# Warm-keeping filler matmuls in the recurrence gaps: a schedule-derived set of projecting steps, and top-up of partly filled windows

A Trainium2 kernel in raw Bass, reviewed for correctness before it was run.

## The reference

~~~python
import numpy as np
import jax
import jax.numpy as jnp
def _softmax(x, axis=-1):
    return jax.nn.softmax(x, axis=axis)
def _gelu(x):
    return jax.nn.gelu(x, approximate=True)
def _silu(x):
    return jax.nn.silu(x)
def _sigmoid(x):
    return jax.nn.sigmoid(x)
def _layernorm(x, axis=-1, eps=1e-05):
    m = jnp.mean(x, axis=axis, keepdims=True)
    v = jnp.var(x, axis=axis, keepdims=True)
    return (x - m) / jnp.sqrt(v + eps)
def _scatter_add(tgt, idx, src, axis=0):
    return tgt.at[idx].add(src)
def _segment_sum(src, seg, n):
    return jax.ops.segment_sum(src, seg, n)
kernel_name = 'mk_cond_resid_d2_seqx_r4_eb20ec'
def setup_inputs(seed: int=0):
    np.random.seed(seed)
    _w = jnp.asarray
    def _rec_inputs():
        import jax
        import jax.numpy as jnp
        _rk = jax.random.key(seed)
        x = -0.0001538 + 1 * jax.random.normal(jax.random.fold_in(_rk, 1), (2, 1024, 256), jnp.float32)
        _lenS = 1024 - jax.random.randint(jax.random.fold_in(_rk, 7), (2,), 0, max(1, 1024 // 4) + 1, jnp.int32)
        _lenS2 = 1024 - jax.random.randint(jax.random.fold_in(_rk, 8), (2,), 0, max(1, 1024 // 4) + 1, jnp.int32)
        cond_1024 = 0.00782532 + 1.00527 * jax.random.normal(jax.random.fold_in(_rk, 11), (2, 256), jnp.float32)
        return (x, cond_1024)
    x, cond_1024 = _rec_inputs()
    def _L0_cond_setup():
        import jax, jax.numpy as jnp
        import numpy as np
        NUM_EXPERTS = 4
        TOP_K = 2
        key = jax.random.key(seed)
        ks = jax.random.split(key, 16)
        B, L, D, E, H = (8, 192, 256, NUM_EXPERTS, 1024)
        s = 0.02
        return {'context_c': jax.random.normal(ks[0], (B, L, D), jnp.float32), 'time_cond': jax.random.normal(ks[1], (B, D), jnp.float32), 'gate_w': jax.random.normal(ks[2], (3 * D, E), jnp.float32) * s, 'gate_b': jnp.zeros((E,), jnp.float32), 'time_w': jax.random.normal(ks[3], (D, 2 * E), jnp.float32) * s, 'time_b': jnp.zeros((2 * E,), jnp.float32), 'ew1': jax.random.normal(ks[4], (E, D, H), jnp.float32) * s, 'eb1': jnp.zeros((E, H), jnp.float32), 'ew2': jax.random.normal(ks[5], (E, H, D), jnp.float32) * s, 'eb2': jnp.zeros((E, D), jnp.float32), 'sw1': jax.random.normal(ks[6], (D, H), jnp.float32) * s, 'sb1': jnp.zeros((H,), jnp.float32), 'sw2': jax.random.normal(ks[7], (H, D), jnp.float32) * s, 'sb2': jnp.zeros((D,), jnp.float32)}
    _L0_cond_all = _L0_cond_setup()
    _L0_cond_in = {k: v for k, v in _L0_cond_all.items() if k in ('gate_w', 'gate_b', 'time_w', 'time_b', 'ew1', 'eb1', 'ew2', 'eb2', 'sw1', 'sb1', 'sw2', 'sb2')}
    del _L0_cond_all
    def _L1_cond_setup():
        import jax, jax.numpy as jnp
        import numpy as np
        B, T, D_IN, V_IN, E = (64, 128, 256, 256, 256)
        key = jax.random.key(seed)
        ks = jax.random.split(key, 16)
        s = 0.01
        return {'video': jax.random.normal(ks[0], (B, V_IN), jnp.float32), 'seq': jax.random.normal(ks[1], (B, T, D_IN), jnp.float32), 'W_z': jax.random.normal(ks[2], (D_IN, E), jnp.float32) * s, 'U_z': jax.random.normal(ks[3], (E, E), jnp.float32) * s, 'C_z': jax.random.normal(ks[4], (V_IN, E), jnp.float32) * s, 'b_z': jnp.zeros((E,), jnp.float32), 'W_r': jax.random.normal(ks[5], (D_IN, E), jnp.float32) * s, 'U_r': jax.random.normal(ks[6], (E, E), jnp.float32) * s, 'C_r': jax.random.normal(ks[7], (V_IN, E), jnp.float32) * s, 'b_r': jnp.zeros((E,), jnp.float32), 'W': jax.random.normal(ks[8], (D_IN, E), jnp.float32) * s, 'U': jax.random.normal(ks[9], (E, E), jnp.float32) * s, 'C': jax.random.normal(ks[10], (V_IN, E), jnp.float32) * s, 'b': jnp.zeros((E,), jnp.float32)}
    _L1_cond_all = _L1_cond_setup()
    _L1_cond_in = {k: v for k, v in _L1_cond_all.items() if k in ('W_z', 'U_z', 'C_z', 'b_z', 'W_r', 'U_r', 'C_r', 'b_r', 'W', 'U', 'C', 'b')}
    del _L1_cond_all
    return {'x': x, 'cond_1024': cond_1024, 'L0_cond_gate_w': _L0_cond_in['gate_w'], 'L0_cond_gate_b': _L0_cond_in['gate_b'], 'L0_cond_time_w': _L0_cond_in['time_w'], 'L0_cond_time_b': _L0_cond_in['time_b'], 'L0_cond_ew1': _L0_cond_in['ew1'], 'L0_cond_eb1': _L0_cond_in['eb1'], 'L0_cond_ew2': _L0_cond_in['ew2'], 'L0_cond_eb2': _L0_cond_in['eb2'], 'L0_cond_sw1': _L0_cond_in['sw1'], 'L0_cond_sb1': _L0_cond_in['sb1'], 'L0_cond_sw2': _L0_cond_in['sw2'], 'L0_cond_sb2': _L0_cond_in['sb2'], 'L1_cond_W_z': _L1_cond_in['W_z'], 'L1_cond_U_z': _L1_cond_in['U_z'], 'L1_cond_C_z': _L1_cond_in['C_z'], 'L1_cond_b_z': _L1_cond_in['b_z'], 'L1_cond_W_r': _L1_cond_in['W_r'], 'L1_cond_U_r': _L1_cond_in['U_r'], 'L1_cond_C_r': _L1_cond_in['C_r'], 'L1_cond_b_r': _L1_cond_in['b_r'], 'L1_cond_W': _L1_cond_in['W'], 'L1_cond_U': _L1_cond_in['U'], 'L1_cond_C': _L1_cond_in['C'], 'L1_cond_b': _L1_cond_in['b']}
def reference(x, cond_1024, L0_cond_gate_w, L0_cond_gate_b, L0_cond_time_w, L0_cond_time_b, L0_cond_ew1, L0_cond_eb1, L0_cond_ew2, L0_cond_eb2, L0_cond_sw1, L0_cond_sb1, L0_cond_sw2, L0_cond_sb2, L1_cond_W_z, L1_cond_U_z, L1_cond_C_z, L1_cond_b_z, L1_cond_W_r, L1_cond_U_r, L1_cond_C_r, L1_cond_b_r, L1_cond_W, L1_cond_U, L1_cond_C, L1_cond_b):
    import jax
    import jax.numpy as jnp
    def _L0_cond_ref(context_c, time_cond, gate_w, gate_b, time_w, time_b, ew1, eb1, ew2, eb2, sw1, sb1, sw2, sb2):
        import jax, jax.numpy as jnp
        import numpy as np
        NUM_EXPERTS = 4
        TOP_K = 2
        B, L, D = context_c.shape
        E, K = (NUM_EXPERTS, TOP_K)
        L_head = L_wrist = L // 3
        head = context_c[:, :L_head]
        wrist = context_c[:, L_head:L_head + L_wrist]
        proprio = context_c[:, L_head + L_wrist:]
        full_agg = context_c.mean(axis=1)
        hp_agg = jnp.concatenate([head, proprio], axis=1).mean(axis=1)
        wp_agg = jnp.concatenate([wrist, proprio], axis=1).mean(axis=1)
        gate_in = jnp.concatenate([full_agg, hp_agg, wp_agg], axis=-1)
        gate_logits = gate_in @ gate_w + gate_b
        mod = jax.nn.silu(time_cond) @ time_w + time_b
        scale, shift = jnp.split(mod, 2, axis=-1)
        gate_logits = gate_logits * (1.0 + scale) + shift
        gate_scores = jax.nn.softmax(gate_logits, axis=-1)
        topk_w, topk_i = jax.lax.top_k(gate_scores, K)
        topk_w = topk_w / (topk_w.sum(axis=-1, keepdims=True) + 1e-08)
        onehot = (topk_i[..., None] == jnp.arange(E)[None, None, :]).astype(context_c.dtype)
        w_be = jnp.sum(topk_w[..., None] * onehot, axis=1)
        mask = np.ones((E, L), dtype=np.float32)
        mask[1, L_head:L_head + L_wrist] = 0.0
        mask[2, :L_head] = 0.0
        mask = jnp.asarray(mask)
        out = jnp.zeros_like(context_c)
        for e in range(E):
            h = jax.nn.gelu(context_c @ ew1[e] + eb1[e], approximate=True)
            y = h @ ew2[e] + eb2[e]
            out = out + w_be[:, e][:, None, None] * mask[e][None, :, None] * y
        shared = jax.nn.gelu(context_c @ sw1 + sb1, approximate=True) @ sw2 + sb2
        return out + shared
    def _L1_cond_ref(video, seq, W_z, U_z, C_z, b_z, W_r, U_r, C_r, b_r, W, U, C, b):
        import jax, jax.numpy as jnp
        import numpy as np
        B, T, D_IN, V_IN, E = (64, 128, 256, 256, 256)
        vz = video @ C_z + b_z
        vr = video @ C_r + b_r
        vh = video @ C + b
        xz = jnp.einsum('btd,de->bte', seq, W_z)
        xr = jnp.einsum('btd,de->bte', seq, W_r)
        xh = jnp.einsum('btd,de->bte', seq, W)
        def step(h, xs):
            xzt, xrt, xht = xs
            z = jax.nn.sigmoid(xzt + h @ U_z + vz)
            r = jax.nn.sigmoid(xrt + h @ U_r + vr)
            hh = jnp.tanh(xht + r * h @ U + vh)
            h_new = (1.0 - z) * h + z * hh
            return (h_new, h_new)
        h0 = jnp.zeros((seq.shape[0], U.shape[0]), seq.dtype)
        xs = (jnp.swapaxes(xz, 0, 1), jnp.swapaxes(xr, 0, 1), jnp.swapaxes(xh, 0, 1))
        _, out_t = jax.lax.scan(step, h0, xs)
        return jnp.swapaxes(out_t, 0, 1)
    x = x + _L0_cond_ref(x, cond_1024, L0_cond_gate_w, L0_cond_gate_b, L0_cond_time_w, L0_cond_time_b, L0_cond_ew1, L0_cond_eb1, L0_cond_ew2, L0_cond_eb2, L0_cond_sw1, L0_cond_sb1, L0_cond_sw2, L0_cond_sb2)
    x = x + _L1_cond_ref(cond_1024, x, L1_cond_W_z, L1_cond_U_z, L1_cond_C_z, L1_cond_b_z, L1_cond_W_r, L1_cond_U_r, L1_cond_C_r, L1_cond_b_r, L1_cond_W, L1_cond_U, L1_cond_C, L1_cond_b)
    return x
_drawn_inputs = setup_inputs
def setup_inputs(seed=0):
    import zlib
    import numpy as np
    out = dict(_drawn_inputs(seed))
    spreads = {'L0_cond_gate_b': (0.0, 2.0),
     'L0_cond_time_b': (0.0, 0.8),
     'L0_cond_eb1': (0.0, 0.371),
     'L0_cond_eb2': (0.0, 0.1),
     'L0_cond_sb1': (0.0, 0.1),
     'L0_cond_sb2': (0.0, 0.1),
     'L1_cond_b_z': (0.0, 2.0),
     'L1_cond_b_r': (0.0, 2.0),
     'L1_cond_b': (0.0, 0.1)}
    factors = {'L0_cond_gate_w': 64.0,
     'L1_cond_W_z': 7.171,
     'L1_cond_U_z': 43.974,
     'L1_cond_C_z': 8.0,
     'L1_cond_W_r': 23.462,
     'L1_cond_U_r': 64.0,
     'L1_cond_C_r': 27.024,
     'L1_cond_U': 4.077,
     'L0_cond_time_w': 5.751}
    for name, (base, spread) in spreads.items():
        noise = np.random.default_rng([zlib.crc32(name.encode()), seed]).standard_normal(out[name].shape)
        drawn = base * np.exp(spread * noise) if base else spread * noise
        out[name] = jnp.asarray(drawn.astype(out[name].dtype))
    for name, factor in factors.items():
        out[name] = (out[name] * factor).astype(out[name].dtype)
    return out
~~~

## The kernel before

This version passed the check below.

Parts that the change does not touch are left out, as marked.

~~~python
from contextlib import ExitStack
import numpy as np
import concourse.bass as bass
from concourse import mybir
ALU = mybir.AluOpType
ACT = mybir.ActivationFunctionType
AX = mybir.AxisListType
F32 = mybir.dt.float32
F16 = mybir.dt.float16
BF16 = mybir.dt.bfloat16
I32 = mybir.dt.int32
P = 128
GATES = 3
R, Z, C = range(GATES)
STEPS = 16
GAIN = 2.0 ** 12
FP16_MAX = 65504.0
ROUND = 2 * STEPS
TC = 64
LAG = 4
HEAD = 13
FILL = 56
H_FILL = 20
IDLE_FILL = (256, 512)
def moe_gru_kernel(nc, x, cond, gate_w, gate_b, time_w, time_b, ew1, eb1, ew2, eb2, sw1, sb1, sw2, sb2,
                   w_z, u_z, c_z, b_z, w_r, u_r, c_r, b_r, w_h, u_h, c_h, b_h, branch_mask, out):
    B, T, D = x.shape
    E, _, H = ew1.shape
    BR = E + 1
    KC = D // P
    XB = T // P
    XCOLS = P * B
    CH = T // TC
    COLS = TC * B
    BODIES = TC // STEPS
    HT = H // P
    SC = STEPS * B
    ST = KC * B
    THIRD = T // 3
    HIDDEN_FROM = {1: (THIRD, 2 * THIRD), 2: (0, THIRD)}
    EXPERTS = [[e for e in range(BR) if e not in HIDDEN_FROM or
                f * TC < HIDDEN_FROM[e][0] or (f + 1) * TC > HIDDEN_FROM[e][1]] for f in range(CH)]
    TILES = [len(present) * HT for present in EXPERTS]
    BASE = [sum(TILES[:f]) for f in range(CH + 1)]
    SCALED = [n - HT for n in TILES]
    SCALED_BASE = [sum(SCALED[:f]) for f in range(CH)]
    FIRST_CHUNK = {e: min(f for f in range(CH) if e in EXPERTS[f]) for e in range(BR)}
    assert KC == 2 and B == 2 and D == 2 * P and BODIES % 2 == 0 and HT % LAG == 0
    w_in = [w_r, w_z, w_h]
    u_in = [u_r, u_z, u_h]
    c_in = [c_r, c_z, c_h]
    b_in = [b_r, b_z, b_h]
    UP, DOWN, PROJECT, BIAS = "up", "down", "project", "bias"
    WIDTH = {UP: KC, DOWN: KC, PROJECT: KC * KC, BIAS: KC}
    def pair(f, i):
        made = [(DOWN, f, i - LAG)] if i >= LAG else []
        if i < TILES[f]:
            return made + [(UP, f, i)]
        return made + ([(UP, f + 1, i - TILES[f])] if f + 1 < CH else [])
    def side_work(c):
        f = c + 1
        work = [item for i in range(HEAD if c >= 0 else 0, TILES[f] + LAG) for item in pair(f, i)]
        later = [pair(f + 1, i) if f + 1 < CH else [] for i in range(LAG, HEAD)]
        work += [(PROJECT, f, R)] + ([(BIAS, f + 1, 0)] if f + 1 < CH else []) + later[0]
        work += [(PROJECT, f, Z)] + later[1] + later[2] + [(PROJECT, f, C)]
        return work + [item for some in later[3:] for item in some]
    UNITS, GELUS, RESIDUALS, PIECES, FIRST_SPLIT = {}, {}, {}, {}, {}
    for c in range(CH - 1):
        needed = sum(WIDTH[kind] for kind, f, i in side_work(c))
        sparse = next(every for every in (2, 3, 4, 8) if 3 * TC - TC // every >= needed + 10)
        slots = [(c * TC + s, window) for s in range(TC)
                 for window in ((0, 1) if s % sparse == sparse - 1 else (0, 1, 1))]
        for kind, f, i in side_work(c):
            if kind == PROJECT:
                earliest = last[0] + 3 if i == R else after + KC
                while slots[0] < (earliest, 0):
                    slots.pop(0)
            for unit in range(WIDTH[kind]):
                at = slots.pop(0)
                UNITS.setdefault(at, []).append((kind, f, i, unit))
            if kind == UP:
                GELUS.setdefault(at[0] + at[1], []).append((f, i))
            if (kind, i) == (DOWN, TILES[f] - 1):
                last = at
                for k in range(KC):
                    RESIDUALS[at[0] + 1 + k] = (f, k)
            if kind == PROJECT:
                after = at[0] + at[1]
                for m in range(KC):
                    PIECES[after + m] = [(f, i, m, b) for b in range(B)]
                FIRST_SPLIT[after + KC] = f
    FIRST_SPLIT = {max(step for step, g in FIRST_SPLIT.items() if g == f): f for f in range(1, CH)}
    ROW_B1, ROW_BG, ROW_COND = 0, BR * HT, BR * HT + GATES * KC
    ROWS = ROW_COND + B * KC
    ctx = ExitStack()
    with ctx:
        def sb(name, shape, dt=F32):
            return ctx.enter_context(nc.sbuf_tensor(name, shape, dt))
        def pb(name):
            return ctx.enter_context(nc.psum_tensor(name, [P, 512], F32))
        def sem(name):
            return ctx.enter_context(nc.semaphore(name))
        x_rows = sb("x_rows", [P, XB, B, D])
        feat = sb("feat", [P, KC, T * B])
        gate_scale = sb("gate_scale", [P, 2, T * B])
        expert_w = sb("expert_w", [P, BR, B])
        branch_rows = sb("branch_rows", [BR, T * B])
        branch_w = sb("branch_w", [BR, B])
        mask_rows = sb("mask_rows", [BR, T])
        bias2_rows = sb("bias2_rows", [BR, D])
        up_w = sb("up_w", [P, BR, KC, H])
        down_w = sb("down_w", [P, BR, HT, D])
        hidden = sb("hidden", [P, LAG, COLS])
        small_rows = sb("small_rows", [P, P])
        small_cols = sb("small_cols", [P, ROWS])
        wx = sb("wx", [P, GATES, KC, D])
        uf = sb("uf", [P, GATES, KC, D])
        cf = sb("cf", [P, GATES, KC, D])
        u_high = sb("u_high", [P, GATES, KC, D], F16)
        u_mid = sb("u_mid", [P, GATES, KC, D], F16)
        gate_bias = sb("gate_bias", [P, GATES, KC, B])
        xpart = sb("xpart", [P, 2, GATES * KC, COLS])
        xrest = sb("xrest", [P, GATES * KC, SC])
        xsplit = sb("xsplit", [P, 3, GATES * KC, SC], BF16)
        h_hist = sb("h_hist", [P, ROUND, 2 * ST])
        h_true = sb("h_true", [P, KC, SC])
        out_feat = sb("out_feat", [P, KC, SC])
        out_rows = sb("out_rows", [SC, D])
        ident = sb("ident", [P, P])
        ident16 = sb("ident16", [P, P], BF16)
        ones = sb("ones", [P, P])
        gate_w_sb = sb("gate_w_sb", [P, 3, KC, E])
        time_w_sb = sb("time_w_sb", [P, KC, 2 * E])
        bias_row = sb("bias_row", [1, 3 * E])
        umax = sb("umax", [P, 1])
        uall = sb("uall", [P, 1])
        w_scale = sb("w_scale", [P, 1])
        h_unscale = sb("h_unscale", [P, 1])
        half_s = sb("half_s", [P, 1])
        seg_sum = sb("seg_sum", [P, 3, KC * B])
        agg = sb("agg", [P, 3, KC, B])
        cond_tanh = sb("cond_tanh", [P, B * KC])
        cond_silu = sb("cond_silu", [P, B * KC])
        modul = sb("modul", [B, 2 * E])
        logit = sb("logit", [B, E])
        small = sb("small", [B, 8])
        score = sb("score", [B, E])
        above = sb("above", [B, E, E])
        equal = sb("equal", [B, E, E])
        before = sb("before", [B, E, E])
        rank = sb("rank", [B, E])
        picked = sb("picked", [B, BR])
        spread = sb("spread", [B, BR, B])
        p_parts = sb("p_parts", [P, 2, KC, FILL], F16)
        keep_warm = sb("keep_warm", [P, max(IDLE_FILL)], BF16)
        h_parts = sb("h_parts", [P, 2, FILL // B, 2 * ST], F16)
        HI, LO = range(2)
        blend = sb("blend", [P, 2 * ST])
        half_h = sb("half_h", [P, ST])
        body_mark = sb("body_mark", [P, 1])
        gate_ps = [pb("r_ps"), pb("z_ps"), pb("c_ps")]
        up_ps = [pb("up0_ps"), pb("up1_ps")]
        y_ps = pb("y_ps")
        xp_ps, rows_ps = pb("xp_ps"), pb("rows_ps")
        turn_ps = [xp_ps, rows_ps]
        AT = 256
        tanh_r, tanh_z = gate_ps[R][:, AT:AT + ST], gate_ps[Z][:, AT:AT + ST]
        cand = gate_ps[C][:, AT:AT + 2 * ST]
        product = gate_ps[R][:, AT + ST:AT + 2 * ST]
        h_fresh = gate_ps[C][:, AT + 2 * ST:AT + 4 * ST]
        h_now = h_hist[:, :, :].rearrange("p s (e two) -> p s e two", two=2)[:, :, :, 1]
        h_fresh_v = h_fresh.rearrange("p (e two) -> p e two", two=2)[:, :, 1]
        c_now = cand.rearrange("p (e two) -> p e two", two=2)[:, :, 1]
        blend_v = blend[:, :].rearrange("p (e two) -> p e two", two=2)
        gain = lambda g: 2.0 * GAIN if g == C else GAIN
        gate_v = [g[:, 0:KC * SC].rearrange("p (m s b) -> p m s b", m=KC, b=B) for g in gate_ps]
        x_in = [sem(f"x_in{i}") for i in range(XB // 2)]
        small_in = sem("small_in")
        gate_in = sem("gate_in")
        mats_in = sem("mats_in")
        u_mats_in = sem("u_mats_in")
        cond_mats_in = sem("cond_mats_in")
        u_chain = sem("u_chain")
        u_split = sem("u_split")
        gate_scales_made = sem("gate_scales_made")
        rows_made = sem("rows_made")
        w_scale_made = sem("w_scale_made")
        expert_w_made = sem("expert_w_made")
        gbias_made = sem("gbias_made")
        ident_made = sem("ident_made")
        pool_chain = sem("pool_chain")
        pool_passed = sem("pool_passed")
        x_turned = sem("x_turned")
        x_copied_dve = sem("x_copied_dve")
        x_copied_act = sem("x_copied_act")
        rows_turned = sem("rows_turned")
        cols_copied = sem("cols_copied")
        umax_local = sem("umax_local")
        umax_shared = sem("umax_shared")
        setup_chain = sem("setup_chain")
        gbias_summed = sem("gbias_summed")
        silu_tanh = sem("silu_tanh")
        silu_made = sem("silu_made")
        agg_made = sem("agg_made")
        logits_made = sem("logits_made")
        logits_shifted = sem("logits_shifted")
        exp_made = sem("exp_made")
        spread_made = sem("spread_made")
        weights_shared = sem("weights_shared")
        scales_made = sem("scales_made")
        up_in = [sem(f"up_in{e}") for e in range(BR)]
        down_in = [sem(f"down_in{e}") for e in range(BR)]
        up_done = sem("up_done")
        down_done = sem("down_done")
        gelu_done = sem("gelu_done")
        scaled = sem("scaled")
        feat_ready = sem("feat_ready")
        xp_done = sem("xp_done")
        xp_ready = sem("xp_ready")
        split_ready = sem("split_ready")
        injected = sem("injected")
        preact = sem("preact")
        act_done = sem("act_done")
        part_ready = sem("part_ready")
        state = sem("state")
        body_h = sem("body_h")
        body_added = sem("body_added")
        h_unscaled = sem("h_unscaled")
        turned = sem("turned")
        turned_copied = sem("turned_copied")
        out_written = sem("out_written")
        PARTS_STEP, STATE_STEP = 4, 6
        block = ctx.enter_context(nc.Block())
        def expert(f, i):
            return EXPERTS[f][i // HT], i % HT
        def scaled_by(f, i):
            return SCALED_BASE[f] + min(i + 1, SCALED[f])
        def scale_tile(engine, f, i):
            e, _ = expert(f, i)
            engine.wait_ge(gelu_done, BASE[f] + i + 1)
            cols = hidden[:, i % LAG, :]
            if e in (1, 2):
                w = gate_scale[:, e - 1, f * COLS:(f + 1) * COLS]
            else:
                cols = cols.rearrange("p (t b) -> p t b", b=B)
                w = expert_w[:, e, :].unsqueeze(1).broadcast_to([P, TC, B])
            engine.tensor_tensor(cols, cols, w, ALU.mult).then_inc(scaled, 1)
        @block.sync
        def _(sp):
            for i in range(XB // 2):
                for b in range(B):
                    sp.dma_start(x_rows[:, 2 * i:2 * i + 2, b, :],
                                 x[b, 2 * i * P:(2 * i + 2) * P, :].rearrange("(c p) d -> p c d", p=P)
                                 ).then_inc(x_in[i], 16)
            sp.sem_inc(out_written, 2 * 16)
            def load_expert(e):
                w1 = ew1[e, :, :] if e < E else sw1
# ... lines 258 to 263 left out
            def store_body(n):
                sp.wait_ge(turned_copied, n + 2)
                for b in range(B):
                    sp.dma_start(out[b, n * STEPS:(n + 1) * STEPS, :], out_rows[b:SC:B, :]
                                 ).then_inc(out_written, 16)
            load_gates(cf, c_in, cond_mats_in)
# ... lines 270 to 273 left out
            for e in sorted(range(2, BR), key=FIRST_CHUNK.get):
                load_expert(e)
            for n in range(CH * BODIES):
                store_body(n)
            sp.wait_ge(out_written, (CH * BODIES + 1) * 2 * 16)
        @block.gpsimd
        def _(pool):
# ... lines 281 to 288 left out
            pool.partition_all_reduce(uall[:, :], umax[:, :], P,
                                      bass.bass_isa.ReduceOp.max).then_inc(umax_shared, 1)
            pool.sem_inc(split_ready, 1)
            pool.memset(out_feat[:, :, :], 0.0).then_inc(body_added, 1)
# ... lines 293 to 312 left out
            def add_body(n):
                first = n % 2 * STEPS
                wait_apart(body_h, n + 1)
                for k in range(KC):
                    pool.tensor_scalar(h_true[:, k, :].rearrange("p (s b) -> p s b", b=B),
                                       h_now[:, first:first + STEPS, k * B:(k + 1) * B],
                                       h_unscale[:, :], None, ALU.mult).then_inc(h_unscaled, 1)
                wait_apart(h_unscaled, KC * (n + 3))
# ... lines 321 to 331 left out
            flat = lambda w: w[:, :, :, :].rearrange("p g k n -> p (g k n)")
            pool.tensor_scalar(flat(uf), flat(uf), w_scale[:, :], FP16_MAX, ALU.mult, ALU.min).then_inc(u_chain, 1)
            pool.wait_ge(u_chain, 1)
            pool.tensor_scalar(flat(uf), flat(uf), -FP16_MAX, None, ALU.max).then_inc(u_chain, 1)
            pool.wait_ge(u_chain, 2)
            pool.tensor_copy(flat(u_high), flat(uf)).then_inc(u_chain, 1)
# ... lines 338 to 341 left out
            split(0, 0)
            for step in range(T):
                n, t = divmod(step, STEPS)
                c, j = divmod(n, BODIES)
                if t == 0 and n > 0:
                    add_body(n - 1)
                if t == 3 and j < BODIES - 1:
                    split(c, j + 1)
                if step in FIRST_SPLIT:
                    split(FIRST_SPLIT[step], 0)
                for f, i in GELUS.get(step, ()):
                    if i < SCALED[f]:
                        scale_tile(pool, f, i)
            add_body(CH * BODIES - 1)
        @block.scalar
        def _(act):
# ... lines 358 to 384 left out
            def gelu(f, i):
# ... lines 386 to 390 left out
                act.activation(hidden[:, i % LAG, :], up_ps[i % 2][:, 0:COLS], ACT.Gelu_apprx_tanh,
                               bias=small_cols[:, ROW_B1 + e * HT + j:ROW_B1 + e * HT + j + 1]).then_inc(gelu_done, 1)
            def gate_tanh(step, g):
                act.wait_ge(preact, step * GATES + g + 1)
                act.activation((c_now, tanh_r, tanh_z)[(g + 1) % GATES].rearrange("p (m b) -> p m b", b=B),
                               gate_v[g][:, :, step % STEPS, :], ACT.Tanh,
                               scale=0.5 / GAIN).then_inc(act_done, 1)
            def input_part(c, g, m, b):
                if m == 0 and b == 0:
                    act.wait_ge(xp_done, c * GATES + (g + 1))
                    if g == 0:
                        act.wait_ge(split_ready, max(c - 1, 0) * BODIES + 1)
                act.activation(
                    xpart[:, c % 2, g * KC + m, :].rearrange("p (t b) -> p t b", b=B)[:, :, b],
# ... lines 405 to 425 left out
            for i in range(LAG + 3, HEAD):
                gelu(1, i)
            for step in range(T):
                for g in range(GATES):
                    gate_tanh(step, g)
                for f, i in GELUS.get(step, ()):
                    gelu(f, i)
                if step % STEPS == 5:
                    copy_rows(step // STEPS)
                for piece in PIECES.get(step, ()):
                    input_part(*piece)
            copy_rows(CH * BODIES)
        @block.vector
        def _(dve):
# ... lines 440 to 494 left out
            link(dve.tensor_tensor(logit[:, :], logit[:, :], modul[:, E:2 * E], ALU.add))
            link(dve.tensor_reduce(small[:, 0:1], logit[:, :], AX.X, ALU.max))
            dve.tensor_scalar(logit[:, :], logit[:, :], small[:, 0:1], None, ALU.subtract
                              ).then_inc(logits_shifted, 1)
# ... lines 499 to 527 left out
            link(dve.tensor_reduce(umax[:, :], uf[:, :, :, :].rearrange("p g k n -> p (g k n)"), AX.X,
                                   ALU.max, apply_absolute_value=True))
            dve.tensor_scalar(umax[:, :], umax[:, :], 2.0 ** -100, None, ALU.max).then_inc(umax_local, 1)
            dve.wait_ge(umax_shared, 1)
            link(dve.tensor_scalar(w_scale[:, :].bitcast(I32), uall[:, :].bitcast(I32), 0x7F800000, None,
                                   ALU.bitwise_and))
            link(dve.reciprocal(w_scale[:, :], w_scale[:, :]))
            link(dve.tensor_scalar(w_scale[:, :], w_scale[:, :], 2.0 ** 14, GAIN * 2.0 ** -6, ALU.mult, ALU.min))
            dve.tensor_scalar(w_scale[:, :], w_scale[:, :], GAIN * 2.0 ** -14, None, ALU.max).then_inc(w_scale_made, 1)
            dve.wait_ge(w_scale_made, 1)
            link(dve.reciprocal(half_s[:, :], w_scale[:, :]))
# ... lines 539 to 552 left out
            def gru_body(n):
                first = n * STEPS
                for t in range(STEPS):
                    gate0 = (first + t) * GATES
                    s0 = (first + t + 1) * STATE_STEP
# ... lines 558 to 563 left out
                    dve.scalar_tensor_tensor(p(HI), tr, 1.0, prev, ALU.add, ALU.mult).then_inc(part_ready, 1)
                    dve.scalar_tensor_tensor(sq(product), tr, 1.0, prev, ALU.add, ALU.mult).then_inc(state, 1)
                    dve.wait_ge(state, s0 + 1)
                    dve.tensor_tensor(p(LO), sq(product), p(HI), ALU.subtract).then_inc(part_ready, 1)
                    dve.wait_ge(act_done, gate0 + 2)
                    dve.tensor_scalar(blend_v[:, :, 0], tz, 1.0, half_s[:, :], ALU.add, ALU.mult).then_inc(state, 1)
                    dve.scalar_tensor_tensor(blend_v[:, :, 1], tz, 1.0, half_h[:, :], ALU.subtract, ALU.mult
                                             ).then_inc(state, 1)
                    if first + t in RESIDUALS:
                        residual(*RESIDUALS[first + t])
                    dve.wait_ge(act_done, gate0 + 3)
                    dve.wait_ge(state, s0 + 3)
                    if t == 0:
                        dve.wait_ge(h_unscaled, KC * (n + 1))
                    dve.tensor_tensor_scan(h_parts[:, HI, 0, :], cand, blend[:, :], 0.0, ALU.mult, ALU.add
                                           ).then_inc(part_ready, 1)
                    dve.tensor_tensor_scan(h_fresh, cand, blend[:, :], 0.0, ALU.mult, ALU.add
                                           ).then_inc(state, 1)
                    dve.tensor_tensor_scan(h_hist[:, (first + t) % ROUND, :], cand, blend[:, :], 0.0, ALU.mult, ALU.add
                                           ).then_inc(state, 1)
                    dve.wait_ge(state, s0 + 4)
                    dve.tensor_tensor(h_parts[:, LO, 0, :], h_fresh, h_parts[:, HI, 0, :],
                                      ALU.subtract).then_inc(part_ready, 1)
                    dve.tensor_scalar(half_h[:, :], h_fresh_v, -0.5, None, ALU.mult).then_inc(state, 1)
                    if t == STEPS - 1:
                        dve.memset(body_mark[:, :], 0.0).then_inc(body_h, 1)
            for i in range(SCALED[0]):
                scale_tile(dve, 0, i)
            make_rows(TC, T).then_inc(rows_made, 1)
            for i in range(LAG - 1):
                scale_tile(dve, 1, i)
            for k in range(KC):
                residual(0, k)
            for i in range(LAG - 1, HEAD):
                scale_tile(dve, 1, i)
            for n in range(CH * BODIES):
                gru_body(n)
        @block.tensor
        def _(pe):
            mm = pe.matmul
            pe.sem_inc(injected, 1)
            pe.wait_ge(ident_made, 3)
            for i in range(XB):
                if i % 2 == 0:
                    pe.wait_ge(x_in[i // 2], B * 16)
                if i >= 2:
                    if i - 2 < XB // 2:
                        pe.wait_ge(x_copied_dve, i - 1)
                    else:
                        pe.wait_ge(x_copied_act, i - 1 - XB // 2)
                for k in range(KC):
                    for b in range(B):
                        at = (k * B + b) * P
                        last = pe.transpose(turn_ps[i % 2][:, at:at + P], x_rows[:, i, b, k * P:(k + 1) * P],
                                            ident[:, :])
                last.then_inc(x_turned, 1)
            pe.wait_ge(small_in, 16 * (2 + GATES + 1))
            pe.transpose(y_ps[:, 0:ROWS], small_rows[0:ROWS, :], ident[0:ROWS, 0:ROWS]).then_inc(rows_turned, 1)
            pe.wait_ge(gate_in, 16 * 7)
            pe.wait_ge(silu_made, 1)
            silu_v = cond_silu[:, :].rearrange("p (b k) -> p k b", k=KC)
            for k in range(KC):
                mm(y_ps[0:B, 0:2 * E], silu_v[:, k, :], time_w_sb[:, k, :], start=(k == 0), stop=False,
                   skip_group_check=True)
            mm(y_ps[0:B, 0:2 * E], ones[0:1, 0:B], bias_row[:, 0:2 * E], start=False, stop=True,
               skip_group_check=True)
            pe.wait_ge(agg_made, 1)
            for s in range(3):
                for k in range(KC):
                    mm(y_ps[0:B, 2 * E:3 * E], agg[:, s, k, :], gate_w_sb[:, s, k, :], start=False, stop=False,
                       skip_group_check=True)
            mm(y_ps[0:B, 2 * E:3 * E], ones[0:1, 0:B], bias_row[:, 2 * E:3 * E], start=False, stop=True,
               skip_group_check=True).then_inc(logits_made, 1)
            pe.wait_ge(cond_mats_in, 16 * GATES)
            pe.wait_ge(cols_copied, 1)
            cond_v = small_cols[:, ROW_COND:ROW_COND + B * KC].rearrange("p (b k) -> p k b", k=KC)
            for g in range(GATES):
                for m in range(KC):
                    at = (g * KC + m) * B
                    for k in range(KC):
                        last = mm(gate_ps[0][:, at:at + B], cf[:, g, k, m * P:(m + 1) * P], cond_v[:, k, :],
                                  start=(g == 0 and m == 0 and k == 0), stop=(k == KC - 1),
                                  skip_group_check=True)
            last.then_inc(gbias_summed, 1)
            pe.wait_ge(spread_made, 1)
            mm(y_ps[:, 0:BR * B], ones[0:B, :], spread[:, :, :].rearrange("q e b -> q (e b)"),
               start=True, stop=True, skip_group_check=True)
            mm(y_ps[0:BR, 16:16 + B], picked[:, :], ident[0:B, 0:B], start=False, stop=True,
               skip_group_check=True).then_inc(weights_shared, 1)
            def output_bias(f, m):
                if m == 0 and f > 0:
                    pe.wait_ge(feat_ready, f * KC)
                mm(y_ps[:, m * COLS:(m + 1) * COLS], bias2_rows[:, m * P:(m + 1) * P],
                   branch_rows[:, f * COLS:(f + 1) * COLS], start=(m == 0), stop=False, skip_group_check=True)
            def up(f, i, k):
                e, j = expert(f, i)
                if k == 0:
                    if f == FIRST_CHUNK[e] and j == 0:
                        pe.wait_ge(up_in[e], 16)
                    if f > 0 or i >= 2:
                        pe.wait_ge(gelu_done, BASE[f] + i - 1)
                last = mm(up_ps[i % 2][:, 0:COLS], up_w[:, e, k, j * P:(j + 1) * P],
                          feat[:, k, f * COLS:(f + 1) * COLS], start=(k == 0), stop=(k == KC - 1),
                          skip_group_check=True)
                if k == KC - 1:
                    last.then_inc(up_done, 1)
            def down(f, i, m):
                e, j = expert(f, i)
                if m == 0:
                    if f == FIRST_CHUNK[e] and j == 0:
                        pe.wait_ge(down_in[e], 16)
                    if e < E:
                        pe.wait_ge(scaled, scaled_by(f, i))
                    else:
                        pe.wait_ge(gelu_done, BASE[f] + i + 1)
                last = mm(y_ps[:, m * COLS:(m + 1) * COLS], down_w[:, e, j, m * P:(m + 1) * P],
                          hidden[:, i % LAG, :], start=False, stop=(m == KC - 1), skip_group_check=True)
                if m == KC - 1:
                    last.then_inc(down_done, 1)
            def gate_input(f, g, m, k):
                if m == 0 and k == 0:
                    if g == 0:
                        pe.wait_ge(feat_ready, (f + 1) * KC)
                    pe.wait_ge(xp_ready, (f * GATES + g) * (KC * B) + 1)
                last = mm(xp_ps[:, m * COLS:(m + 1) * COLS], wx[:, g, k, m * P:(m + 1) * P],
                          feat[:, k, f * COLS:(f + 1) * COLS], start=(m == 0 and k == 0),
                          stop=(k == KC - 1), skip_group_check=True)
                if m == KC - 1 and k == KC - 1:
                    last.then_inc(xp_done, 1)
            def side_unit(kind, f, i, unit):
                if kind == UP:
                    up(f, i, unit)
                elif kind == DOWN:
                    down(f, i, unit)
                elif kind == PROJECT:
                    gate_input(f, i, *divmod(unit, KC))
                else:
                    output_bias(f, unit)
            def turn_body(n):
                pe.wait_ge(body_added, n + 1)
                for k in range(KC):
                    last = pe.transpose(rows_ps[0:SC, k * P:(k + 1) * P], out_feat[:, k, :], ident[:, :])
                last.then_inc(turned, 1)
            def inject(g, last_of_body):
                for i in range(3):
                    last = mm(gate_ps[g][:, 0:KC * SC], ident16[:, :],
                              xsplit[:, i, g * KC:(g + 1) * KC, :].rearrange("p k n -> p (k n)"),
                              start=(i == 0), stop=(i == 2), skip_group_check=True)
                if last_of_body:
                    last.then_inc(injected, 1)
            HIGH_PRODUCTS = [(m, k, w) for m in range(KC) for k in range(KC) for w in (u_high, u_mid)]
            LOW_PRODUCTS = [(m, k, u_high) for m in range(KC) for k in range(KC)]
            def recur(g, t, part, i, product, width):
                m, k, w = product
                moving = (p_parts[:, i, k, 0:width] if part is p_parts else
                          h_parts[:, i, 0:width // B, (2 * k) * B + 1:(2 * k + 2) * B:2])
                return mm(gate_ps[g][:, m * SC + t * B:m * SC + t * B + width],
                          w[:, g, k, m * P:(m + 1) * P], moving, start=False,
                          stop=i == LO and k == KC - 1, skip_group_check=True)
            def gap_work(n, t, window):
                if t == 1 and window == 1:
                    turn_body(n)
                units = UNITS.get((n * STEPS + t, window), ())
                for unit in units:
                    side_unit(*unit)
                if not units:
                    idle_ps = up_ps[0] if n >= (CH - 2) * BODIES else xp_ps
                    for _ in range(1 + window):
                        mm(idle_ps[:, 0:IDLE_FILL[window]], ident16[:, :], keep_warm[:, 0:IDLE_FILL[window]],
                           start=True, stop=True, skip_group_check=True)
            def gru_body(n, last):
                for t in range(STEPS):
                    before_n = (n * STEPS + t) * PARTS_STEP
                    pe.wait_ge(part_ready, before_n + 3)
                    for product in HIGH_PRODUCTS:
                        recur(R, t, h_parts, HI, product, H_FILL)
                    if t == 0:
                        inject(Z, False)
                    early = 0 if t == 0 else 3
                    for product in HIGH_PRODUCTS[:early]:
                        recur(Z, t, h_parts, HI, product, H_FILL)
                    pe.wait_ge(part_ready, before_n + 4)
                    for product in LOW_PRODUCTS:
                        last_mm = recur(R, t, h_parts, LO, product, B)
                    last_mm.then_inc(preact, 1)
                    for product in HIGH_PRODUCTS[early:]:
                        recur(Z, t, h_parts, HI, product, H_FILL)
                    for product in LOW_PRODUCTS:
                        last_mm = recur(Z, t, h_parts, LO, product, H_FILL)
                    last_mm.then_inc(preact, 1)
                    if t == 0:
                        pe.wait_ge(state, (n * STEPS + 1) * STATE_STEP)
                        inject(C, True)
                    gap_work(n, t, 0)
                    pe.wait_ge(part_ready, before_n + 5)
                    for product in HIGH_PRODUCTS:
                        recur(C, t, p_parts, HI, product, FILL)
                    pe.wait_ge(part_ready, before_n + 6)
                    for product in LOW_PRODUCTS:
                        last_mm = recur(C, t, p_parts, LO, product, B)
                    last_mm.then_inc(preact, 1)
                    gap_work(n, t, 1)
                    if t == STEPS - 1 and not last:
                        pe.wait_ge(split_ready, n + 3)
                        inject(R, False)
            pe.wait_ge(scales_made, 1)
            for m in range(KC):
                output_bias(0, m)
            for kind, f, i in side_work(-1):
                if (kind, f) == (PROJECT, 0) and i == 0:
                    pe.wait_ge(mats_in, 16 * GATES)
                if kind == BIAS:
                    pe.wait_ge(rows_made, 1)
                for unit in range(WIDTH[kind]):
                    side_unit(kind, f, i, unit)
            pe.wait_ge(u_split, 1)
            pe.wait_ge(gbias_made, 1)
            pe.wait_ge(split_ready, 2)
            inject(R, False)
            for n in range(CH * BODIES):
                gru_body(n, n == CH * BODIES - 1)
            turn_body(CH * BODIES)
_INS = ['x', 'cond_1024', 'L0_cond_gate_w', 'L0_cond_gate_b', 'L0_cond_time_w', 'L0_cond_time_b',
        'L0_cond_ew1', 'L0_cond_eb1', 'L0_cond_ew2', 'L0_cond_eb2', 'L0_cond_sw1', 'L0_cond_sb1',
        'L0_cond_sw2', 'L0_cond_sb2', 'L1_cond_W_z', 'L1_cond_U_z', 'L1_cond_C_z', 'L1_cond_b_z',
        'L1_cond_W_r', 'L1_cond_U_r', 'L1_cond_C_r', 'L1_cond_b_r', 'L1_cond_W', 'L1_cond_U',
        'L1_cond_C', 'L1_cond_b']
def kernel(**inputs):
    import concourse.bacc as bacc
    from concourse.bass_utils import run_bass_kernel_spmd
    nc = bacc.Bacc("TRN2", target_bir_lowering=False, num_devices=1)
    arrays = {f"in_{name}": np.ascontiguousarray(inputs[name]) for name in _INS}
    b, t, d = arrays["in_x"].shape
    branches = arrays["in_L0_cond_ew1"].shape[0] + 1
    mask = np.ones((branches, t), np.float32)
    mask[1, t // 3:2 * (t // 3)] = 0.0
    mask[2, :t // 3] = 0.0
    arrays["in_branch_mask"] = mask
    args = [nc.dram_tensor(name, a.shape, mybir.dt.from_np(a.dtype), kind="ExternalInput").ap()
            for name, a in arrays.items()]
    out = nc.dram_tensor("out", (b, t, d), F32, kind="ExternalOutput").ap()
    moe_gru_kernel(nc, *args, out)
    r = run_bass_kernel_spmd(nc, [arrays], core_ids=[0])
    return r.results[0]["out"]
~~~

## The change

The recurrence leaves two gaps per step on the tensor engine. Side units of the next chunk's expert layers and projections fill them, and filler matmuls fill the gaps that have no units. The change also tops up a gap that holds fewer units than it has room for, so that the tensor engine stays busy and its clock stays up. A new set, `PROJECTING`, holds the steps from a chunk's first projection unit until just after the scalar engine has copied its last piece. In those steps partly filled windows get no top-up, because the filler's target bank `xp_ps` is then in use.

~~~diff
--- before.py
+++ after.py
@@ -88,8 +88,13 @@
                 after = at[0] + at[1]
                 for m in range(KC):
                     PIECES[after + m] = [(f, i, m, b) for b in range(B)]
                 FIRST_SPLIT[after + KC] = f
+    PROJECTING = set()
+    for f in range(1, CH):
+        steps = ([step for (step, _), units in UNITS.items() for kind, g, *_ in units if (kind, g) == (PROJECT, f)]
+                 + [step for step, made in PIECES.items() if made[0][0] == f])
+        PROJECTING |= set(range(min(steps), max(steps) + 2))
     FIRST_SPLIT = {max(step for step, g in FIRST_SPLIT.items() if g == f): f for f in range(1, CH)}
     ROW_B1, ROW_BG, ROW_COND = 0, BR * HT, BR * HT + GATES * KC
     ROWS = ROW_COND + B * KC
     ctx = ExitStack()
@@ -725,11 +730,11 @@
                     turn_body(n)
                 units = UNITS.get((n * STEPS + t, window), ())
                 for unit in units:
                     side_unit(*unit)
-                if not units:
+                if not units or n * STEPS + t not in PROJECTING:
                     idle_ps = up_ps[0] if n >= (CH - 2) * BODIES else xp_ps
-                    for _ in range(1 + window):
+                    for _ in range(1 + window - len(units)):
                         mm(idle_ps[:, 0:IDLE_FILL[window]], ident16[:, :], keep_warm[:, 0:IDLE_FILL[window]],
                            start=True, stop=True, skip_group_check=True)
             def gru_body(n, last):
                 for t in range(STEPS):
~~~

## The check

The check is the build for the chip, then a run in the instruction-level simulator with its race detector on. The run must end, and the outputs must be finite and agree with the reference within bounds. The ways it can end:

A. it passes
B. a data race: two accesses to the same memory (SBUF, PSUM or DRAM) that nothing orders, a PSUM bank conflict among them
C. a semaphore race: a wait that different increments can meet, or an increment or clear that is not ordered with a wait and can change what the wait sees
D. deadlock or hang: instructions wait on each other for ever, whether the build finds the cycle, the simulator stops, or the run times out
E. NaN or inf turns up in an output or on the way
F. wrong values: finite, but they differ from the reference by more than the check allows
G. a read of memory that was never written or still holds another tile's data, or an access out of bounds
H. the build refuses the kernel: no space, an operand or instruction that the hardware rules do not allow, or a check of the builder such as low-precision accumulation
I. the chip stops the program with an error

## The review, before the run

**What changes in the instruction stream.** A window holds at most one unit (window 0) or two (window 1), so `1 + window - len(units)` is never negative. An empty window gets the same filler as before. The only new matmul is one 512-column filler in window 1 of a step whose window 1 holds a single unit, outside `PROJECTING`. Those include the sparse steps, `s % sparse == sparse - 1`, and possibly the tail of the work list.

**Building `PROJECTING`.** Every f from 1 to 15 has three PROJECT items and their PIECES, so `min` and `max` have data. It is computed after the loop that fills both tables. No buffer, semaphore or count changes. Safe.

**Filler into `xp_ps` (n < 56).** The bank is written by `gate_input` and read by `input_part` on the scalar engine. The set covers the first unit through the last piece's step plus one. A top-up at the next step follows PE waits on `part_ready`. DVE raises those after waiting on `act_done` for gates that come behind the pieces in scalar program order. The set-up uses of `xp_ps` (the turns of x, chunk 0's projection) finish before the step loop's fillers by the same chain. Safe.

**Filler into `up_ps[0]` (n >= 56).** T = 1024 and TC = 64 give CH = 16 and BODIES = 4, so `(CH - 2) * BODIES` is 56, which is step 896, the start of c = 14. That chunk still carries side work, because `range(CH - 1)` includes 14. Its f = 15 has all five branches, so 40 tiles.
- UP 13..39 gives 54 units, DOWN 9..39 gives 62 and PROJECT gives 12: 128 in all.
- 192 - 32 = 160 >= 138, so `sparse` is 2 and every odd step has one unit in window 1.
- `PROJECTING` for f = 15 begins only after about 46 steps of UP and DOWN work. It protects `xp_ps`, while the filler here targets `up_ps[0]`, which the even UP tiles are using.

The units run D0, D1, U0, U1 per i from i = 13, five per two steps:
- Tile 14 (even, so `up_ps[0]`) has U0 and U1 in step 898, window 1. `GELUS` places its gelu at step 899.
- Step 899, window 1, holds only the second half of DOWN 11. The new filler then writes `up_ps[0][:, 0:512]` with `start=True`.
- At step 899 the scalar engine runs three `gate_tanh` and then the gelu that reads `up_ps[0][:, 0:COLS]`. The third tanh waits on the same C-gate `preact` that PE has just raised before entering window 1.
- PE has no wait for that gelu. `down` waited on tile 11's hidden data. The next `up` (tile 15) waits `gelu_done >= BASE[f] + 14`, which covers tiles 0..13 only, and it comes after the filler anyway.

So the PE write and the ACT read of one PSUM bank are unordered. The Trainium skill's page on PSUM says that simultaneous access by two engines to one bank and quadrant is a collision error, so this is more than a detector formality.

A second fault follows at step 901. There the single window-1 unit is U0 of tile 16, again in `up_ps[0]`. The filler lands between k = 0 and k = 1 and replaces the partial sum. U1 with `start=False` then adds to filler data. PE order makes that no race, but tile 16's activations for f = 15 would be wrong, reaching the last 64 time steps.

In the old code fillers in c = 14 came only in empty windows. The UP and DOWN stretch has none, since every window there holds at least one unit, which is why `up_ps[0]` was an acceptable target.

**Other hazards.** Shapes and dtypes match the existing filler. `keep_warm` is already read by it. No new wait exists, so no deadlock arises. The filler increments nothing, so counts hold.

**Least trust:** the `idle_ps` choice for n in 56..59 combined with the new top-up condition.

Chances: A 3%, B 82%, C 1%, D 1%, E 1%, F 10%, G 1%, H 0%, I 1%.

Forecast: B.

## The result

The version failed with a data race.

~~~text
PsumBankConflict: PSUM bank conflict (core 0): Activation READ(up0_ps) and the earlier PE WRITE(up0_ps) both use PSUM bank 3, partitions 0-31, and nothing orders them: the earlier instruction is PE instruction #35912 and engine Activation is only synchronized with PE instructions through #35910. Two engines may not access one 2048-byte PSUM bank within the same 32-partition quadrant at the same time, reads included and whether or not their bytes overlap (here partitions 0-127 on PE and 0-127 on Activation): the bank is one single-ported RAM per partition and the hardware does not arbitrate. On trn2 the NEFF runs to completion and NRT reports TRAINIUM_NC_ERROR_TYPE_PSUM_COLLISION (NRT_EXEC_COMPLETED_WITH_ERR, code 1004), a colliding read can return corrupted data and a colliding Activation or DVE write is mostly dropped; measured for every pairing of a PE write, an Activation read or write and a DVE read or write in one block, clean across quadrants and across banks. Order the two with a semaphore wait, or put them on different banks. (neuron-cc's scheduler fences such pairs, in a pass concourse does not run; Tile serializes the accesses to each PSUM bank.)
Prior Instruction I-69376 :  PE Matmult out=[dt.float32@up0_ps_set:[[512, 128], [1, 512]]] in=[dt.bfloat16@keep_warm_set:[[512, 128], [1, 512]], dt.bfloat16@ident16_set:[[128, 128], [1, 128]]] start_tensor_calc=True stop_tensor_calc=True tile_size=(128, 128) tile_position=(0, 0) 
Current Instruction I-9863 : ACT Activation wait:S[down_done]>=539 out=[dt.float32@hidden_set+256:[[512, 128], [1, 128]]] in=[dt.float32@up0_ps_set:[[512, 128], [1, 128]], dt.float32@small_cols_set+14:[[50, 128], [1, 1]], 1, 0] func=ActivationFunctionType.Gelu_apprx_tanh  update:S[gelu_done]++1
~~~

## The repair

A later version passed the same check. Against the failing version:

~~~diff
--- before.py
+++ after.py
@@ -726,19 +726,19 @@
                           w[:, g, k, m * P:(m + 1) * P], moving, start=False,
                           stop=i == LO and k == KC - 1, skip_group_check=True)
             def gap_work(n, t, window):
                 if t == 1 and window == 1:
                     turn_body(n)
                 units = UNITS.get((n * STEPS + t, window), ())
                 for unit in units:
                     side_unit(*unit)
                 if not units or n * STEPS + t not in PROJECTING:
-                    idle_ps = up_ps[0] if n >= (CH - 2) * BODIES else xp_ps
+                    idle_ps = up_ps[0] if n >= (CH - 2) * BODIES and not units else xp_ps
                     for _ in range(1 + window - len(units)):
                         mm(idle_ps[:, 0:IDLE_FILL[window]], ident16[:, :], keep_warm[:, 0:IDLE_FILL[window]],
                            start=True, stop=True, skip_group_check=True)
             def gru_body(n, last):
                 for t in range(STEPS):
                     before_n = (n * STEPS + t) * PARTS_STEP
                     pe.wait_ge(part_ready, before_n + 3)
                     for product in HIGH_PRODUCTS:
                         recur(R, t, h_parts, HI, product, H_FILL)
~~~

## Why

**The fault.** Three lines cause it together. The condition `if not units or n * STEPS + t not in PROJECTING:` lets a filler into a window that already holds a unit. The count `1 + window - len(units)` gives one filler to a window 1 with one unit. The unchanged choice `idle_ps = up_ps[0] if n >= (CH - 2) * BODIES else xp_ps` sends it to `up_ps[0]` from n = 56, while the UP tiles of the last chunk still use that bank. `PROJECTING` does not help, because it tracks the use of `xp_ps`.

**Which tile.** The failing activation reads `small_cols_set+14`. With `ROW_B1 = 0` and `HT = 8` this is e = 1, j = 6. It writes `hidden_set+256`, slot 256 / 128 = 2, and reads `up0_ps`.

The chunks have 40 tiles each, except nine with 32: f = 0..4 lack branch 2 and f = 6..9 lack branch 1. So `BASE[15]` is 15 * 40 - 72 = 528. Tile 14 of chunk 15 fits the bias column, the slot and the bank. The wait `S[down_done]>=539` equals 528 + 11, which is tile 10 done, the previous user of that slot. The line that sets this wait is left out, so that reading is inferred.

**Order of events.** For c = 14 the units number 128, `sparse` is 2, and the work starts at `(DOWN, 15, 9)`.

- Step 896 takes DOWN 9 and the first half of UP 13.
- Step 897 takes the second half of UP 13 and the first half of DOWN 10.
- Step 898 takes the second half of DOWN 10 in window 0, then both halves of UP 14 in window 1. `GELUS` sets that gelu at 898 + 1 = 899.
- Step 899 takes DOWN 11, one half in each window.

Window 1 of step 899 therefore has one unit and gains a filler over all 512 columns of `up_ps[0]`.

The scalar engine reaches the gelu after the third `gate_tanh`, which waits for the C gate's `preact`. PE raises that count just before window 1. The message agrees: synchronization reaches #35910 and the filler is #35912. That fits #35910 as the matmul that raises `preact` and #35911 as the second half of DOWN 11. No PE wait between UP 14 and the filler covers this gelu. The next `up`, tile 15, asks only for `BASE[f] + 14`, which is tiles 0 to 13.

**A second fault behind it (not run).** Tile 16 has its first half in window 1 of step 901 and its second in window 0 of step 902. The filler between them, with `start=True`, would discard the first half's partial sum. PE order makes this a wrong value, not a race.

**The repair.** It adds `and not units` to the choice of `idle_ps`. Top-ups now always go to `xp_ps`, and only wholly empty windows of the last two chunks send fillers to `up_ps[0]`. In c = 14 no window is empty while UP and DOWN units run. Later fillers follow DOWN 38, which waited for the gelu of tile 38, the last user of `up_ps[0]`.

The `PROJECTING` lines, unchanged, keep top-ups out of `xp_ps` while a projection uses it. This is a cure: the write leaves the bank in use, and the tile 16 overwrite goes with it. The filler count is not involved in the repair. The repaired version passed the same check.

**Not settled.** The run stopped at this first conflict, so the effect on output values is not shown.

## On a chip

Yes, harm is likely: the Trainium skill's PSUM page reports that a matmul write and a ScalarE read in one bank and quadrant at once raise `PSUM_COLLISION` and can return wrong data, and the tool message says the same. By the code, a filler that lands before the gelu reads would also replace tile 14's pre-activations. No chip run is shown, and whether the two overlap there depends on timing; the overwrite of tile 16's partial sum, by the code, does not.

## The review in hindsight

The review was right in letter and place. The deciding step was to lay the units of c = 14 into their slots. That put both halves of tile 14 in step 898, its gelu in step 899, and a top-up in window 1 of the same step.

The review then compared waits by number. The third tanh hangs on the `preact` that PE raises just before the window, and the next `up` waits only for `BASE[f] + 14`. The message's two numbers, #35910 for the last synchronized PE instruction and #35912 for the filler, fit that account.

It also explained why the old code was safe with the same bank: "every window there holds at least one unit", so no filler ran in that stretch.

Its tile 16 finding follows from the same slot table but is not run. No real flaw shows.

## What to carry to other kernels

When a change widens the condition under which dummy writes are issued, check again every scratch bank they may hit, because the old choice may have been safe only while the old condition held. A guard built from one bank's lifetime says nothing about another bank. For each new write, find the last reader on another engine and the exact wait count that covers it. Look also for a `start=True` write between two halves of an open accumulation, since matmul writes land in PSUM in program order, and such an overwrite need not show up as a race.
